# A change to a kernel

A Trainium2 kernel in raw Bass. Each change is traced through the code before it is run; then its result is given, and at the end why.

## The kernel

This version passes the check below. Parts that the changes do not touch are left out, as marked.

~~~python
from contextlib import ExitStack
import numpy as np
import concourse.bass as bass
from concourse import mybir
fp32 = mybir.dt.float32
fp32r = mybir.dt.float32r
ALU = mybir.AluOpType
ACT = mybir.ActivationFunctionType
AX = mybir.AxisListType.X
BATCH, SEQ, DIM = 64, 64, 256
ROWS = BATCH * SEQ
PART = 128
TILES = ROWS // PART
# ... lines 14 to 19 left out
        self.turn = k + c // 2
# ... lines 21 to 23 left out
def past(eng, sem, count):
    if not (isinstance(count, int) and count <= 0):
        eng.wait_ge(sem, count)
def hold(eng, sem, count, held):
    if not (isinstance(count, int) and count <= 0):
        eng.wait_ge(sem, count)
        if not isinstance(count, int):
# ... lines 31 to 37 stand in the diff
    def __init__(self):
        self.n = 0
    def one(self):
        self.n += 1
        return 1
class Router:
# ... lines 44 to 50 stand in the diff
        self.KC = DIM // PART
        self.pieces = max(GRP // 2, 1)
        self.router = sb("router", [PART, self.KC, EXPERTS])
        self.norm_w = sb("norm_w", [PART, self.KC]) if norm == "rms" else None
        self.tri, self.ones = sb("tri", [PART, PART]), sb("ones", [PART, PART])
        self.thr, self.order = sb("thr", [PART, TILES]), sb("order", [PART, 1])
# ... lines 57 to 62 stand in the diff
        self.wsum = sb("wsum", [PART, n])
        self.count, self.blocks_of = sb("count", [PART, EXPERTS]), sb("blocks_of", [PART, EXPERTS])
        self.run = [sb(f"run{i}", [PART, self.pad + EXPERTS]) for i in range(2)]
        self.base, self.ended, self.passed = sb("base", [PART, EXPERTS]), sb("ended", [PART, EXPERTS]), sb("passed", [PART, 1])
        self.kept, self.map_row = sb("kept", [PART, EXPERTS + n * EXPERTS]), sb("map_row", [1, self.blocks])
        self.slot = sb("slot", [PART, n, TOP], U32)[:] if slot is None else slot
        self.wk = sb("wk", [PART, n, TOP])[:] if wk is None else wk
        self.expert = sb("expert", [1, self.blocks], U32)[:] if expert is None else expert
# ... lines 71 to 76 stand in the diff
        self.passed_ready, self.map_ready, self.map_out = sem("passed"), sem("map"), sem("map_out")
        self.idx_ready, self.wk_ready, self.expert_ready = sem("idx"), sem("wk"), sem("expert")
        self.sent, self.saved = sem("sent"), sem("saved")
    def load(self, sp):
        c = self.c
        for dst, src in ((self.router, c[self.stage + "_router"]), (self.tri, c["moe_tri"]), (self.ones, c["moe_ones"]),
                         (self.thr, c["moe_thr"]), (self.order, c["moe_order"])):
            sp.dma_start(dst[:], src).then_inc(self.const_in, 16)
        if self.norm == "rms":
            sp.dma_start(self.norm_w[:], c[self.stage + "_norm_w"]).then_inc(self.const_in, 16)
# ... lines 87 to 92 left out
    def prepare(self, dve):
        dve.wait_ge(self.zeroed, 4)
        dve.wait_ge(self.const_in, 16 * (6 if self.norm == "rms" else 5))
        for k in range(self.KC if self.norm == "rms" else 0):
            dve.tensor_scalar(self.router[:, k, :], self.router[:, k, :], self.norm_w[:, k:k + 1], None, ALU.mult
                              ).then_inc(self.router_ready, 1)
    def spread(self, dve, g, row):
        stats, mv, var = self.stats, self.mv, self.var
        for t in range(self.GRP):
            dve.bn_stats(stats[:, t, :], row(self.GRP * g + t)).then_inc(self.stat, self.stat_ticks.one())
        dve.wait_ge(self.stat, self.stat_ticks.n)
        for t in range(self.GRP):
            dve.bn_aggr(mv[:, t, :], stats[:, t, :]).then_inc(self.stat, self.stat_ticks.one())
        dve.wait_ge(self.stat, self.stat_ticks.n)
        past(dve, self.rstd_ready, g)
        if self.norm == "layer":
            dve.tensor_scalar_add(var[:], mv[:, :, 1], EPS).then_inc(self.var_ready, 1)
        else:
            dve.tensor_tensor(var[:], mv[:, :, 0], mv[:, :, 0], ALU.mult).then_inc(self.stat, self.stat_ticks.one())
            dve.wait_ge(self.stat, self.stat_ticks.n)
            dve.tensor_tensor(var[:], var[:], mv[:, :, 1], ALU.add).then_inc(self.stat, self.stat_ticks.one())
            dve.wait_ge(self.stat, self.stat_ticks.n)
            dve.tensor_scalar_add(var[:], var[:], EPS).then_inc(self.var_ready, 1)
    def root(self, pool, g):
# ... lines 117 to 131 stand in the diff
            for k in range(self.KC):
                mm = pe.transpose(out[:, t * DIM + k * PART:t * DIM + (k + 1) * PART],
                                  self.rows[:, first + t, k * PART:(k + 1) * PART], ident)
        mm.then_inc(self.t_ready, 1)
    def keep_turned(self, act, n, src, ht):
        act.wait_ge(self.t_ready, n + 1)
        past(act, self.s_ready, n // self.pieces)
        act.activation(ht, src, ACT.Copy).then_inc(self.ht_ready, 1)
    def grade(self, pe, g, tiles, out, ht):
        if g == 0:
            pe.wait_ge(self.const_in, 16 * (6 if self.norm == "rms" else 5))
            past(pe, self.router_ready, self.KC if self.norm == "rms" else 0)
        pe.wait_ge(self.ht_ready, self.pieces * (g + 1))
        for t in range(tiles):
            for k in range(self.KC):
                mm = pe.matmul(out[:, t * self.EXPERTS:(t + 1) * self.EXPERTS], ht[:, t * DIM + k * PART:t * DIM + (k + 1) * PART],
                               self.router[:, k, :], start=(k == 0), stop=(k == self.KC - 1))
        mm.then_inc(self.s_ready, 1)
    def keep_scores(self, act, g, tiles, src):
        if g == 0:
            act.wait_ge(self.zeroed, 4)
        act.wait_ge(self.s_ready, g + 1)
        act.activation(self.score[:, g * tiles:(g + 1) * tiles, 0:self.EXPERTS],
                       src.rearrange("p (t e) -> p t e", t=tiles), ACT.Copy).then_inc(self.score_out, 1)
    def choose(self, dve, first, tiles, graded):
        s = slice(first, first + tiles)
        E, route, ticks, top8, TOP = self.EXPERTS, self.route, self.ticks, self.top8, self.TOP
        dve.wait_ge(self.score_out, graded)
        for t in range(first, first + tiles):
            dve.max(top8[:, t, :], self.score[:, t, 0:E]).then_inc(route, ticks.one())
        dve.wait_ge(route, ticks.n)
        dve.memset(top8[:, s, TOP:8], LOWEST).then_inc(route, ticks.one())
        dve.tensor_tensor(self.weight[:, s, :], self.score[:, s, 0:E], top8[:, s, 0:1].to_broadcast([PART, tiles, E]), ALU.subtract
                          ).then_inc(self.shifted, 1)
        dve.wait_ge(route, ticks.n)
        for t in range(first, first + tiles):
            dve.match_replace(self.left[:, t, :], top8[:, t, :], self.score[:, t, :], MARK).then_inc(route, ticks.one())
        dve.wait_ge(route, ticks.n)
        dve.tensor_tensor(self.picked[:, s, :], self.left[:, s, 0:E], self.score[:, s, 0:E], ALU.not_equal
                          ).then_inc(route, ticks.one())
    def tally(self, dve):
        dve.wait_ge(self.route, self.ticks.n)
        dve.tensor_reduce(self.count[:], self.picked[:].rearrange("p t e -> p e t"), AX, ALU.add).then_inc(self.count_ready, 1)
    def rank(self, pe, out):
        E, n = self.EXPERTS, self.n
        pe.wait_ge(self.count_ready, 1)
        pe.matmul(out[:, 0:E], self.ones[:], self.count[:], start=True, stop=True)
        ranks = out[:, E:E + n * E].rearrange("p (t e) -> p t e", e=E)
        mm = pe.matmul(ranks, self.tri[:], self.picked[:], start=True, stop=False)
        for t in range(n - 1):
            mm = pe.matmul(ranks[:, t + 1:, :], self.ones[:], self.picked[:, t:t + 1, :].to_broadcast([PART, n - 1 - t, E]),
                           start=False, stop=(t == n - 2))
        mm.then_inc(self.rank_ready, 1)
    def keep_ranks(self, act, src):
        act.wait_ge(self.rank_ready, 1)
        act.activation(self.kept[:], src[:, 0:self.EXPERTS * (self.n + 1)], ACT.Copy).then_inc(self.rank_out, 1)
    def place(self, dve):
        E, n, route, ticks, run, pad = self.EXPERTS, self.n, self.route, self.ticks, self.run, self.pad
# ... lines 190 to 219 left out
    def map_blocks(self, pe, out, ident):
        pe.wait_ge(self.passed_ready, 1)
        pe.matmul(out[0:1, 0:self.blocks], self.passed[:], ident[:, 0:self.blocks], start=True, stop=True).then_inc(self.map_ready, 1)
    def keep_map(self, act, src):
        act.wait_ge(self.map_ready, 1)
        act.activation(self.map_row[:], src[0:1, 0:self.blocks], ACT.Copy).then_inc(self.map_out, 1)
    def exps(self, act, stretches):
        act.wait_ge(self.shifted, stretches)
        act.activation(self.weight[:], self.weight[:], ACT.Exp).then_inc(self.exp_ready, 1)
    def weigh(self, dve):
        E, n, route, ticks, weight, wsum = self.EXPERTS, self.n, self.route, self.ticks, self.weight, self.wsum
# ... lines 231 to 251 left out
    def send(self, pool, first, last):
        to = self.c["moe_rows"][self.h]
        if first == 0:
            pool.wait_ge(self.idx_ready, 1)
        for n in range(first, min(last, self.n * self.TOP)):
            t, k = divmod(n, self.TOP)
            pool.indirect_dma_start(
                out=to, out_offset=bass.IndirectOffsetOnAxis(ap=self.slot[:, t, k:k + 1], axis=0),
                in_=self.rows[:, t, :], in_offset=None, bounds_check=self.blocks * PART - 1, oob_is_err=False
            ).then_inc(self.sent, 16)
# ... lines 262 to 266 left out
    def leave(self, sp):
        sp.wait_ge(self.idx_ready, 1)
        sp.dma_start(self.out[0], self.slot).then_inc(self.saved, 16)
        sp.wait_ge(self.wk_ready, self.TOP)
        sp.dma_start(self.out[1], self.wk).then_inc(self.saved, 16)
        sp.wait_ge(self.expert_ready, 1)
        sp.dma_start(self.out[2], self.expert).then_inc(self.saved, 16)
    def finish(self, sp):
        sp.wait_ge(self.saved, 48)
        sp.wait_ge(self.sent, 16 * self.n * self.TOP)
CLEAR = 768
CLEARS = (16, 11)
def stage_softmax_attention(nc, x_in, x_out, ctx, c):
# ... lines 280 to 286 stand in the diff
    with st:
        w_in = sb("w_in", [PART, 5, PART])
        w_out = sb("w_out", [PART, PART])
        cos_t, sin_t = sb("cos", [PART, 2 * T]), sb("sin", [PART, 2 * T])
        cols = sb("cols", [PART, 8])
        ident_f, ident = sb("ident_f", [PART, PART]), sb("ident", [PART, PART], fp32r)
        gate, shift = sb("gate", [PART, 1]), sb("shift", [PART, 1])
# ... lines 294 to 296 left out
        stats, mv = sb("stats", [PART, 6]), sb("mv", [PART, 2])
        var_eps, rstd = sb("var_eps", [PART, 1]), sb("rstd", [PART, 1])
# ... lines 299 to 309 left out
        rsum, on = sb("rsum", [PART, T]), sb("on", [PART, 2, T])
        y, xo = sb("y", [PART, 2, T]), sb("xo", [PART, KEEP, T])
        turned = sb("turned", [PART, T])
        route = Router(nc, st, "soft", "moe0", 0, c, 8, 2, "layer", 1)
        ps = lambda n, w: st.enter_context(nc.psum_tensor("soft_" + n, [PART, w], fp32))
# ... lines 315 to 319 left out
        const_in, zeroed, gate_ready, shift_ready = sem("const_in"), sem("zeroed"), sem("gate"), sem("shift")
        ident_ready, rep_init, bias_mm = sem("ident"), sem("rep_init"), sem("bias_mm")
        x_in_s, c_in_s = ([sem(f"{n}{i}") for i in range(RING // LOAD)] for n in ("x", "c"))
        stats_ready, var_ready, rstd_ready, xn_ready = sem("stats"), sem("var"), sem("rstd"), sem("xn")
# ... lines 324 to 331 left out
        y_ready, xo_ready = sem("y"), sem("xo")
# ... lines 333 to 338 left out
        routed = lambda n: 0 <= n < ROUTED
        RANK = ROUTED + 6
# ... lines 341 to 343 left out
        with nc.Block() as block:
# ... lines 345 to 349 left out
                def load(m):
                    past(sp, xo_ready, LOAD * (m - 3))
                    past(sp, v_ready, LOAD * (m - 3))
                    at = slice(LOAD * (m % 4), LOAD * (m % 4) + LOAD)
                    for buf, src, done in ((xt, x_in, x_in_s), (ct, ctx, c_in_s)):
                        sp.dma_start(buf[:, at, :], src[LOAD * m:LOAD * (m + 1)].rearrange("t p d -> p t d")
                                     ).then_inc(done[m % 4], 16)
# ... lines 357 to 393 left out
            def _(pool):
# ... lines 395 to 404 left out
                for i in every:
# ... lines 406 to 419 left out
                    if live(t):
                        pool.wait_ge(o_out, GROUPS * (t + 1))
# ... lines 422 to 428 left out
                    if live(n):
# ... lines 430 to 435 left out
                        pool.tensor_tensor(parts[:, n % 2, 0:4:2, :], roped[:].rearrange("p (n t) -> p n t", n=2),
                                           parts[:, n % 2, 1:4:2, :].bitcast(fp32), ALU.subtract).then_inc(lo_ready, 1)
                    if live(t):
# ... lines 439 to 449 stand in the diff
                act.wait_ge(zeroed, 6)
                act.activation(gate[:], cols[:, 6:7], ACT.Tanh).then_inc(gate_ready, 1)
                act.activation(rep[:].rearrange("p s g t -> p (s g) t"),
                               roped[:].unsqueeze(1).to_broadcast([PART, 4 * GROUPS, 2 * T]),
                               ACT.Identity, bias=cols[:, 5:6]).then_inc(rep_init, 1)
# ... lines 455 to 460 left out
                def keep(t, g):
                    if live(t):
                        act.wait_ge(pv_done, GROUPS * t + g + 1)
                        if g == 0:
                            past(act, pack_in[t % 2], PACK * (t // 2))
                        act.activation(o_raw[:, t % 2, g, :], p_o[g % 2][:, 0:T], ACT.Copy).then_inc(o_out, 1)
                for i in every:
# ... lines 468 to 481 left out
                    if live(n):
                        past(act, peak_in[n % 2], 64 * (n // 2))
                        act.activation(peak[0:HEADS, n % 2, :], p_x[0][0:HEADS, T:2 * T], ACT.Copy).then_inc(peak_ready, 1)
                    n = i + 3
                    if live(n):
                        past(act, pv_done, GROUPS * (n - 3))
                        act.activation(vaug[:, n % 4, :, :, 0:KC].rearrange("p c h k -> p (c h) k"),
                                       p_x[0][:, 0:T].rearrange("p (n k) -> p n k", k=KC), ACT.Copy).then_inc(vaug_ready, 1)
# ... lines 490 to 495 stand in the diff
                        route.keep_ranks(act, p_x[0])
                        route.exps(act, ROUTED // STRETCH)
                    if i == RANK + 1:
                        route.keep_map(act, p_x[0])
# ... lines 500 to 506 left out
                    if live(t):
                        act.wait_ge(wo_ready, t + 1)
                        if t == 0:
                            act.wait_ge(shift_ready, 1)
                        past(act, xo_ready, t - 1)
                        act.activation(y[:, t % 2, :], p_x[1][:, 0:T], ACT.Identity, bias=shift[:], scale=gate[:]
                                       ).then_inc(y_ready, 1)
            @block.vector
            def _(dve):
# ... lines 516 to 546 left out
                for i in every:
                    new = i + 5
                    maxima(i, 0)
                    if live(new):
# ... lines 551 to 556 left out
                        dve.tensor_scalar_add(var_eps[:], mv[:, 1:2], EPS).then_inc(var_ready, 1)
# ... lines 558 to 566 left out
                    if live(new):
                        dve.wait_ge(rstd_ready, new + 1)
                        past(dve, qkrot_ready, new - 1)
                        dve.tensor_scalar(xn[:, new % 2, :], xt[:, new % RING, :], mv[:, 0:1], rstd[:],
                                          ALU.subtract, ALU.mult).then_inc(xn_ready, 1)
# ... lines 572 to 578 stand in the diff
                    if i == RANK - 1:
                        route.tally(dve)
                    if i == RANK + 1:
                        route.place(dve)
# ... lines 583 to 590 left out
            def _(pe):
                pe.wait_ge(const_in, 16 * NCONST)
                pe.matmul(p_x[0][:, 0:8], w_out[:], cols[:], start=True, stop=True).then_inc(bias_mm, 1)
                pe.wait_ge(ident_ready, 1)
                pe.wait_ge(shift_ready, 1)
                def weigh(i, k):
                    if not live(i):
                        return
                    g, rows = pair(k)
                    if k == 0:
                        pe.wait_ge(peak_in[i % 2], 64 * (i // 2 + 1))
                    past(pe, prob_ready, PAIRS * i + k)
                    for sc in range(HALF):
                        at = T + sc * PART
                        for h, j in enumerate(rows):
                            of = slice(32 * j, 32 * j + SPLIT + 1)
                            mm = pe.matmul(p_b[:, (2 * h + sc) * T:(2 * h + sc + 1) * T],
                                           rep[of, i % 4, g, at:at + PART], rep[of, i % 4, g, 0:T], start=True, stop=True)
                    mm.then_inc(b_ready, 1)
                def score(i, at):
# ... lines 611 to 613 left out
                    g, rows = pair(k ^ 1)
# ... lines 615 to 714 left out
def _tables():
# ... lines 716 to 721 left out
    of = _rows() % 8
    return {"sa_cos": np.concatenate([cos8[of] * s, cos8[of]], 1).astype(f),
            "sa_sin": np.concatenate([sin8[of] * s, sin8[of]], 1).astype(f)}
def _layout_softmax_attention(a):
    f = np.float32
    perm = np.arange(64).reshape(8, 2, 4)[:, ::-1].reshape(64)
    rows = _rows()
# ... lines 729 to 744 left out
    cols[:, 7] = np.tile(bv, 2)[rows]
    return {"sa_w_in": w_in, "sa_w_out": w_out, "sa_cols": cols}
CHUNK = 512
CHUNKS = ROWS // CHUNK
# ... lines 749 to 755 stand in the diff
    PARTS = len(COUNT)
    FIRST = [sum(COUNT[:h]) for h in range(PARTS)]
    tiles_of = lambda h: range(FIRST[h], FIRST[h] + COUNT[h])
    NEW = COUNT[1]
    GRP = 4
    GROUPS = NEW // GRP
    BLOCKS = [moe_blocks(n, EXPERTS, TOP) for n in COUNT]
    START = [sum(BLOCKS[:h]) for h in range(PARTS)]
    ALL = sum(BLOCKS)
    part_of = lambda b: max(h for h in range(PARTS) if START[h] <= b)
    SLOTS = [n * PART for n in BLOCKS]
    W2 = 2 * HIDDEN
    RAWS = 2 if MC == 1 else 4
    st = ExitStack()
    sem = lambda n: nc.alloc_semaphore(f"{name}_{n}")
    xs_rows = c["moe_rows"]
    ys_rows = [nc.dram_tensor(f"{name}_ys_rows{h}", (SLOTS[h], DIM), fp32, kind="Internal").ap() for h in range(PARTS)]
    with st:
        def sb(n, s, d=fp32, of=st):
            return of.enter_context(nc.sbuf_tensor(f"{name}_{n}", s, d))
# ... lines 776 to 787 stand in the diff
        xd = sb("xd", [PART, SUMS, DIM])
        if 2 * TOP + SUMS < NEW:
            sb("gap", [PART, (NEW - 2 * TOP - SUMS) * DIM])
        sk = sb("sk", [PART, SUMS, DIM]) if norm == "rms" else None
        ident = sb("ident", [PART, PART])
        g_col, gate = sb("g_col", [PART, 1]), sb("gate", [PART, 1])
        wk, slot_id = sb("wk", [PART, TILES, TOP]), sb("slot_id", [PART, TILES, TOP], U32)
        expert_of = sb("expert_of", [1, ALL], U32)
        new = slice(FIRST[1], TILES)
        route = Router(nc, st, name, name, 1, c, EXPERTS, TOP, norm, GRP, slot_id[:, new, :], wk[:, new, :], expert_of[:, START[1]:], x_new)
        bank = lambda n: st.enter_context(nc.psum_tensor(f"{name}_{n}", [PART, CHUNK], fp32))
        p_t, p_gu, p_at, p_y = ([bank(f"{n}{i}") for i in range(2)] for n in ("pt", "pgu", "pat", "py"))
        const_in, gate_ready, table_in = sem("const_in"), sem("gate"), sem("table")
        x_in_s = [sem(f"x{g}") for g in range(GROUPS)]
        raw_in = [sem(f"raw{i}") for i in range(RAWS)]
        down_in, whi_ready, wlo_ready, gated = sem("down"), sem("whi"), sem("wlo"), sem("gated")
# ... lines 804 to 806 left out
        at_mm, at_ready, y_mm, y_ready = sem("at_mm"), sem("at"), sem("y_mm"), sem("y")
        ys_out = [sem(f"ys{i}") for i in range(3)]
        yg_in = [sem(f"yg{i}") for i in range(2)]
# ... lines 810 to 815 stand in the diff
        with nc.Block() as block:
            @block.sync
            def _(sp):
                def load_w(e):
                    past(sp, wlo_ready, e - RAWS + 1)
# ... lines 821 to 842 stand in the diff
                    if b == START[1]:
                        sp.wait_ge(route.sent, 16 * NEW * TOP)
                    past(sp, xt_mm, b - 2)
# ... lines 846 to 868 left out
                behind = [t for t in (combined_behind(b) for b in range(ALL)) if t is not None]
# ... lines 870 to 881 left out
            def _(pool):
# ... lines 883 to 898 left out
                pool.wait_ge(table_in, 48)
                pool.wait_ge(route.sent, 16 * NEW * TOP)
                fetch(0)
                fetch(1)
            @block.scalar
# ... lines 904 to 915 stand in the diff
                        act.activation(w_hi[:, e, :, :], raw[:, e % RAWS, :, :], ACT.Copy).then_inc(whi_ready, KC)
                    else:
# ... lines 918 to 932 stand in the diff
                        past(act, gu_mm, b + 1)
                        act.activation(xt_hi[:, b % 2, :, :], p_t[b % 2][:, 0:DIM].rearrange("p (k t) -> p k t", k=KC),
                                       ACT.Copy).then_inc(xhi_ready, 1)
# ... lines 936 to 939 left out
                                       ).then_inc(silu_ready, 1)
                    if 0 <= b < ALL:
                        act.wait_ge(at_mm, b + 1)
# ... lines 943 to 948 stand in the diff
                        h, at_ = part_of(n), (n - START[part_of(n)]) * PART
                        act.dma_start(ys_rows[h][at_:at_ + PART], ys[:, n % 3, :]
                                      ).then_inc(ys_out[n % 3], 16)
# ... lines 952 to 963 stand in the diff
                        if norm == "layer":
                            op = dve.tensor_tensor(w_lo[:, e, k, :], raw[:, e % RAWS, k, :], w_hi[:, e, k, :].bitcast(fp32), ALU.subtract)
                        else:
# ... lines 967 to 989 stand in the diff
                    row = xd[:, t % SUMS, :]
                    for k in range(TOP):
                        past(dve, added, sums.n if k else 0)
# ... lines 993 to 998 left out
                    if norm == "rms":
                        dve.wait_ge(added, sums.n)
                        dve.scalar_tensor_tensor(out=row, in0=row, scalar=gate[:], in1=sk[:, t % SUMS, :],
                                                 op0=ALU.mult, op1=ALU.add).then_inc(final, 1)
                dve.wait_ge(table_in, 48)
                dve.wait_ge(gate_ready, 1)
                for b in range(-2, ALL + 1):
                    if b + 2 < ALL:
                        dve.wait_ge(xhi_ready, b + 3)
                        past(dve, gu_mm, b + 1)
                        dve.tensor_tensor(xt_lo[:, b % 2, :, :], p_t[b % 2][:, 0:DIM].rearrange("p (k t) -> p k t", k=KC),
                                          xt_hi[:, b % 2, :, :].bitcast(fp32), ALU.subtract).then_inc(xlo_ready, 1)
                    if 0 <= b + 1 < ALL:
                        dve.wait_ge(silu_ready, b + 2)
                        past(dve, at_mm, b)
                        dve.tensor_tensor(act_f[:, (b + 1) % 2, :], silu[:, (b + 1) % 2, :],
                                          p_gu[(b + 1) % 2][:, HIDDEN:W2], ALU.mult).then_inc(act_ready, 1)
                    if b >= 1:
                        n = b - 1
# ... lines 1018 to 1023 stand in the diff
                for t in range(sum(combined_behind(b) is not None for b in range(ALL)), TILES):
                    combine(t)
# ... lines 1026 to 1043 stand in the diff
                    for k in range(KC):
                        mm = pe.transpose(p_t[b % 2][:, k * PART:(k + 1) * PART], xs[:, b % 3, k * PART:(k + 1) * PART],
                                          ident[:])
                    mm.then_inc(xt_mm, 1)
# ... lines 1048 to 1057 left out
                def turn_act(b):
                    pe.wait_ge(act_ready, b + 1)
                    past(pe, at_ready, b - 1)
                    for m in range(MC):
                        mm = pe.transpose(p_at[b % 2][:, m * PART:(m + 1) * PART],
# ... lines 1063 to 1069 stand in the diff
                                       w_d[:, bass.ds(e, 1), m, :].rearrange("p a d -> p (a d)"),
                                       start=(m == 0), stop=(m == MC - 1))
                    mm.then_inc(y_mm, 1)
                owner = {}
                for b in range(-2, ALL + 1):
                    if b + 2 < ALL:
# ... lines 1076 to 1081 stand in the diff
                    if 0 <= b < ALL:
# ... lines 1083 to 1088 stand in the diff
    col = lambda v: np.full((128, 1), v, f)
    return {"ident": np.eye(128, dtype=f),
            "moe_tri": np.triu(np.ones((128, 128), f), 1), "moe_ones": np.ones((128, 128), f),
# ... lines 1092 to 1096 left out
def stage_linear_attention(nc, x_in, x_out, ctx, c):
    KC, TPC, HEADS, HC, F = 2, CHUNK // PART, 16, 16, 64
    PAIRS, HALF = HEADS // 2, 4
    E = HC + 1
    WQ, WK, WV, WFQ, WFK, WEND = 0, 512, 1024, 1536, 2048, 2560
    st = ExitStack()
    sb = lambda n, s, d=fp32: st.enter_context(nc.sbuf_tensor(f"la_{n}", s, d))
    sem = lambda n: nc.alloc_semaphore(f"la_{n}")
    with st:
# ... lines 1106 to 1108 left out
        ident, cols, mask = sb("ident", [PART, PART]), sb("cols", [PART, 8]), sb("mask", [PART, TILES])
        bv, bo = sb("bv", [PART, DIM]), sb("bo", [PART, DIM])
        gate, half_neg = sb("gate", [PART, 1]), sb("half_neg", [PART, TPC])
        rows = sb("rows", [PART, 2, 2, TPC, DIM])
        stats, mv = sb("stats", [PART, TPC, 6]), sb("mv", [PART, TPC, 2])
        var_eps, rstd = sb("var_eps", [PART, TPC]), sb("rstd", [PART, TPC])
# ... lines 1115 to 1122 left out
        on, o_t = sb("on", [PART, 2, DIM]), sb("o_t", [PART, 2, DIM])
        xr, y, xo = sb("xr", [PART, 2, DIM]), sb("y", [PART, DIM]), sb("xo", [PART, 2, DIM])
        bank = lambda n: st.enter_context(nc.psum_tensor(f"la_{n}", [PART, CHUNK], fp32))
        p_t, p_k, p_v, p_kv, p_q, p_y = (bank(n) for n in ("ptt", "pk", "pv", "pkv", "pq", "py"))
        p_p = [bank(f"pp{i}") for i in range(2)]
        const_in, zeroed, gate_ready = sem("const_in"), sem("zeroed"), sem("gate")
        whi_ready, wlo_ready = sem("whi"), sem("wlo")
        in_s = [sem(f"in{i}") for i in range(2)]
        xr_s = [sem(f"xr{i}") for i in range(2)]
        stat, var_ready, rstd_ready, hn_ready = sem("stat"), sem("var"), sem("rstd"), sem("hn")
# ... lines 1133 to 1137 left out
        ot_mm, ot_ready, y_mm, y_ready, xo_ready = sem("ot_mm"), sem("ot"), sem("y_mm"), sem("y"), sem("xo")
# ... lines 1139 to 1167 left out
                def load(ch):
                    for k, src in enumerate((x_in, ctx)):
                        sp.dma_start(rows[:, ch.slot, k, :, :],
                                     src[bass.ds(ch.n * TPC, TPC)].rearrange("t p d -> p t d")).then_inc(in_s[ch.slot], 16)
# ... lines 1172 to 1432 left out
    wq, wk, wv, wo = (np.asarray(a[f"L1_xattn_W{n}"]) for n in "qkvo")
# ... lines 1434 to 1450 left out
QHEADS, KVHEADS, HD, RQ = 32, 8, 64, 4
def stage_causal_attention(nc, x_in, z_out, c):
    KC, PAIRS, TPC, M5 = 2, 4, CHUNK // PART, RQ + 1
    PIECE = 1024
    ZB = 3
    WQ, WK, WV, WO, WEND = 0, 4096, 5120, 6144, 10240
    PIECES = WEND // PIECE
    UNITS = CHUNKS * PAIRS
    STEPS = 2 * UNITS
    SPC = 2 * PAIRS
    st = ExitStack()
    sb = lambda n, s, d=fp32: st.enter_context(nc.sbuf_tensor(f"ca_{n}", s, d))
    sem = lambda n: nc.alloc_semaphore(f"ca_{n}")
    with st:
        w_hi, w_lo = (sb(n, [PART, WEND], fp32r) for n in ("w_hi", "w_lo"))
        ident, ident_r = sb("ident", [PART, PART]), sb("ident_r", [PART, PART], fp32r)
# ... lines 1467 to 1470 left out
        stats, mv = sb("stats", [PART, TPC, 6]), sb("mv", [PART, TPC, 2])
        var_eps, rstd = sb("var_eps", [PART, TPC]), sb("rstd", [PART, TPC])
# ... lines 1473 to 1477 left out
        RAWS = 2 * M5 * CHUNK // PIECE
# ... lines 1479 to 1484 left out
        route = Router(nc, st, "ca", "moe1", 0, c, 16, 4, "rms", TPC)
        bank = lambda n, w=1: st.enter_context(nc.psum_tensor(f"ca_{n}", [PART, w * CHUNK], fp32))
        p_s, p_p, p_t = bank("ps", 2), bank("pp"), bank("p_t")
        p_o, p_y = [bank(f"po{i}") for i in range(2)], [bank(f"py{i}") for i in range(2)]
        const_in, zeroed, const_r = sem("const_in"), sem("zeroed"), sem("const_r")
        raw_in = [sem(f"raw{i}") for i in range(RAWS)]
        whi_ready, wlo_ready = sem("whi"), sem("wlo")
        x_loaded = [sem(f"x{i}") for i in range(ZB)]
        stat, square, var_ready, rstd_ready = sem("stat"), sem("square"), sem("var"), sem("rstd")
# ... lines 1494 to 1499 left out
        s_ready, top_ready, sm_ready, prob_ready = sem("s"), sem("top"), sem("sm"), sem("prob")
        sum_ready, rsum_ready, pn_ready = sem("sum"), sem("rsum"), sem("pn")
        pt_mm, pt_ready = sem("pt_mm"), sem("pt")
        pv_ready, othi_ready, otlo_ready = sem("pv"), sem("othi"), sem("otlo")
        y_ready, zn_ready = sem("y"), sem("zn")
# ... lines 1505 to 1511 stand in the diff
        def scaled(n):
            out, at = [], n * PIECE
            while at < (n + 1) * PIECE:
# ... lines 1515 to 1534 left out
        def routing(n, place):
            ch, j = step_of(n)
            return ch - 1 if j == place and 0 <= ch - 1 < ROUTED else None
        RANK = SPC * (ROUTED + 1)
        routed_row = lambda r: lambda t: z[:, r % ZB, t - TPC * r, :]
        with nc.Block() as block:
# ... lines 1541 to 1588 left out
            def _(pool):
# ... lines 1590 to 1601 left out
                for n in steps:
# ... lines 1603 to 1613 left out
                    for place, norm in ((2, 1), (3, 2)):
                        new = fresh(n, place)
                        if new is not None:
                            root(new, norm)
                    for u, m in now[1:]:
# ... lines 1619 to 1625 stand in the diff
                for n in range(PIECES):
                    act.wait_ge(raw_in[n % RAWS], 16 * (n // RAWS + 1))
                    cuts = scaled(n)
                    for i, (lo, hi, k) in enumerate(cuts):
                        op = act.activation(w_hi[:, n * PIECE + lo:n * PIECE + hi], raw[n % RAWS][:, lo:hi], ACT.Copy,
                                            scale=1.0 if k is None else norm_w[:, k:k + 1])
                        if i == len(cuts) - 1:
                            op.then_inc(whi_ready, 1)
                def fetch(u, m):
# ... lines 1635 to 1638 left out
                    act.activation(q_f[:, p % 2, :], p_p[:], ACT.Copy).then_inc(qf_ready, 1)
# ... lines 1640 to 1998 left out
    scale = f(1 / np.sqrt(HD))
    mask = np.tile(np.where(np.tril(np.ones((64, 64), bool)), 0, -1e30).astype(f), (2, 1))
    wq, wk, wv, wo = (np.asarray(a[f"L1_ffn_w{n}"]) for n in "qkvo")
# ... lines 2002 to 2042 left out
~~~

## The check

Each version is built for the chip and then run in the instruction-level simulator with its race detector on. The run must end, and the outputs must be finite and agree with the reference within bounds. A version can fail by a data race, a semaphore race, a deadlock, NaN or inf, wrong values, a read of memory that it has not written, or a refusal by the build. The simulator fills memory that was never written with NaN and refuses most reads of bytes that still belong to an earlier tile.

## Change 1, to the kernel above

~~~diff
--- before.py
+++ after.py
@@ -31,7 +31,7 @@
             eng.sem_inc(held, 1)
 LOWEST, MARK = -3.0e38, -3.2e38
 U32 = mybir.dt.uint32
-MOE_TILES = (20, 12)
+MOE_TILES = {"moe0": (16, 16), "moe1": (20, 12)}
 def moe_blocks(tiles, experts, top):
     return (tiles * PART * top - experts) // PART + experts
 class Ticks:
@@ -44,7 +44,7 @@
     def __init__(self, nc, st, name, stage, h, c, EXPERTS, TOP, norm, GRP, slot=None, wk=None, expert=None, rows=None):
         sb = lambda n, s, d=fp32: st.enter_context(nc.sbuf_tensor(f"{name}_r_{n}", s, d))
         sem = lambda n: nc.alloc_semaphore(f"{name}_r_{n}")
-        n = MOE_TILES[h]
+        n = MOE_TILES[stage][h]
         self.n, self.h, self.c, self.stage, self.EXPERTS, self.TOP, self.norm, self.GRP = n, h, c, stage, EXPERTS, TOP, norm, GRP
         self.blocks = moe_blocks(n, EXPERTS, TOP)
         self.pad = EXPERTS // 2
@@ -57,6 +57,7 @@
         self.rows = sb("rows", [PART, n, DIM]) if rows is None else rows
         self.stats, self.mv = sb("stats", [PART, GRP, 6]), sb("mv", [PART, GRP, 2])
         self.var, self.rstd, self.half_neg = sb("var", [PART, GRP]), sb("rstd", [PART, GRP]), sb("half_neg", [PART, GRP])
+        self.shift = sb("shift", [PART, GRP])
         self.score, self.left = sb("score", [PART, n, EXPERTS + 8]), sb("left", [PART, n, EXPERTS + 8])
         self.top8 = sb("top8", [PART, n, 8])
         self.weight, self.picked, self.key = (sb(x, [PART, n, EXPERTS]) for x in ("weight", "picked", "key"))
@@ -71,6 +72,7 @@
         self.stat_ticks, self.ticks = Ticks(), Ticks()
         self.const_in, self.zeroed, self.router_ready = sem("const_in"), sem("zeroed"), sem("router_ready")
         self.stat, self.var_ready, self.rstd_ready, self.row_ready = sem("stat"), sem("var"), sem("rstd"), sem("row")
+        self.shift_ready = sem("shift")
         self.t_ready, self.ht_ready, self.s_ready, self.score_out = sem("t"), sem("ht"), sem("s"), sem("score_out")
         self.route, self.shifted, self.exp_ready = sem("route"), sem("shifted"), sem("exp")
         self.count_ready, self.rank_ready, self.rank_out = sem("count"), sem("rank"), sem("rank_out")
@@ -117,15 +119,23 @@
         pool.wait_ge(self.var_ready, g + 1)
         past(pool, self.row_ready, self.GRP * g)
         pool.tensor_tensor(self.rstd[:], self.var[:], self.half_neg[:], ALU.pow).then_inc(self.rstd_ready, 1)
-    def scale(self, eng, g, row):
-        eng.wait_ge(self.rstd_ready, g + 1)
+    def centre(self, dve, g):
+        dve.wait_ge(self.rstd_ready, g + 1)
+        past(dve, self.row_ready, self.GRP * g)
+        dve.scalar_tensor_tensor(out=self.shift[:], in0=self.mv[:, :, 0], scalar=-1.0, in1=self.rstd[:],
+                                 op0=ALU.mult, op1=ALU.mult).then_inc(self.shift_ready, 1)
+    def scale(self, act, g, row):
+        if self.norm == "layer":
+            act.wait_ge(self.shift_ready, g + 1)
+        else:
+            act.wait_ge(self.rstd_ready, g + 1)
         for i in range(self.GRP):
             t = self.GRP * g + i
             if self.norm == "layer":
-                eng.tensor_scalar(self.rows[:, t, :], row(t), self.mv[:, i, 0:1], self.rstd[:, i:i + 1],
-                                  ALU.subtract, ALU.mult).then_inc(self.row_ready, 1)
+                act.activation(self.rows[:, t, :], row(t), ACT.Identity, scale=self.rstd[:, i:i + 1], bias=self.shift[:, i:i + 1]
+                               ).then_inc(self.row_ready, 1)
             else:
-                eng.activation(self.rows[:, t, :], row(t), ACT.Copy, scale=self.rstd[:, i:i + 1]).then_inc(self.row_ready, 1)
+                act.activation(self.rows[:, t, :], row(t), ACT.Copy, scale=self.rstd[:, i:i + 1]).then_inc(self.row_ready, 1)
     def turn(self, pe, first, tiles, out, ident):
         pe.wait_ge(self.row_ready, first + tiles)
         for t in range(tiles):
@@ -280,7 +290,7 @@
     HEADS, GROUPS, KC, T, HALF, PAIRS = 16, 4, 8, 256, 2, 8
     SPLIT = 3 * KC
     LOAD, RING, KEEP = 4, 16, 4
-    ROUTED, STRETCH, SENDS = MOE_TILES[0], 4, 6
+    ROUTED, STRETCH, SENDS = MOE_TILES["moe0"][0], 4, 4
     st = ExitStack()
     sb = lambda n, s, d=fp32: st.enter_context(nc.sbuf_tensor("soft_" + n, s, d))
     sem = lambda n: nc.alloc_semaphore("soft_" + n)
@@ -439,11 +449,11 @@
                         pool.wait_ge(rsum_ready, t + 1)
                         past(pool, wo_ready, t - 1)
                         pool.tensor_tensor(on[:, t % 2, :], packed[:, t % 2, :], rsum[:], ALU.mult).then_inc(on_ready, 1)
-                    if i > RANK + 1:
+                    if RANK + 1 < i < TILES:
                         if i == RANK + 2:
                             pool.wait_ge(cleared[0], 16 * CLEARS[0])
                         route.send(pool, SENDS * (i - RANK - 2), SENDS * (i - RANK - 1))
-                route.send(pool, SENDS * (TILES + 1 - RANK), 2 * ROUTED)
+                route.send(pool, SENDS * (TILES - RANK - 2), 2 * ROUTED)
             @block.scalar
             def _(act):
                 act.wait_ge(const_in, 16 * NCONST)
@@ -490,6 +500,8 @@
                     exp(i, 6)
                     keep(i, 1)
                     exp(i, 7)
+                    if routed(i - 4):
+                        route.scale(act, i - 4, lambda t: xo[:, t % KEEP, :])
                     if routed(i - 5):
                         route.keep_turned(act, i - 5, p_x[0][:, 0:T], turned[:])
                     if i == RANK:
@@ -572,7 +584,7 @@
                     maxima(i, 5)
                     maxima(i, 6)
                     if routed(i - 4):
-                        route.scale(dve, i - 4, lambda t: xo[:, t % KEEP, :])
+                        route.centre(dve, i - 4)
                     maxima(i, 7)
                     if routed(i - 6) and (i - 5) % STRETCH == 0:
                         route.choose(dve, i - 5 - STRETCH, STRETCH, i - 5)
@@ -749,7 +761,7 @@
 def stage_experts(nc, name, x_in, x_out, w_gate, w_up, w_down, c, EXPERTS, HIDDEN, TOP, norm, skip=None):
     KC = DIM // PART
     MC = HIDDEN // PART
-    COUNT = MOE_TILES
+    COUNT = MOE_TILES[name]
     EVERY = TOP // 2
     SUMS = 6 // EVERY
     STORE_LAG, LOAD_LAG = 4, 5
@@ -776,12 +788,12 @@
         w_hi, w_lo = (sb(n, [PART, EXPERTS, KC, W2], fp32r) for n in ("w_hi", "w_lo"))
         with ExitStack() as early:
             raw = sb("raw", [PART, RAWS, KC, W2], of=early)
-            ht = sb("ht", [PART, GRP * DIM], of=early)
         w_d = sb("w_d", [PART, EXPERTS, MC, DIM])
         xs, ys = sb("xs", [PART, 3, DIM]), sb("ys", [PART, 3, DIM])
         xt_hi, xt_lo = (sb(n, [PART, 2, KC, PART], fp32r) for n in ("xt_hi", "xt_lo"))
         silu, act_f = (sb(n, [PART, 2, HIDDEN]) for n in ("silu", "act_f"))
         at = sb("at", [PART, 2, MC, PART])
+        ht = sb("ht", [PART, GRP * DIM])
         with ExitStack() as early:
             x_new = sb("x_new", [PART, NEW, DIM], of=early)
         yg = sb("yg", [PART, 2, TOP, DIM])
@@ -810,6 +822,11 @@
         xd_in = [sem(f"xd{i}") for i in range(SUMS)]
         added, final = sem("added"), sem("final")
         stored = [sem(f"stored{i}") for i in range(SUMS)]
+        UNDER = RAWS * KC * W2 // (MC * DIM)
+        behind = lambda b, first: next((g for g in range(GROUPS) if b == first + 3 * g), None)
+        MEASURE, SCALE, TURN, GRADE, CHOOSE = 0, 1, 2, 4, 5
+        RANK = CHOOSE + 3 * GROUPS
+        PLACE, MAP, WEIGH = RANK + 1, RANK + 3, RANK + 5
         def combined_behind(b):
             t, rest = divmod(b - START[1] - 6, EVERY)
             return t if rest == 0 and 0 <= t < COUNT[0] and b < ALL else None
@@ -821,22 +838,26 @@
                     for at_, w in ((0, w_gate), (HIDDEN, w_up)):
                         sp.dma_start(raw[:, e % RAWS, :, at_:at_ + HIDDEN], w[e].rearrange("(k p) h -> p k h", p=PART)
                                      ).then_inc(raw_in[e % RAWS], 16)
+                def load_down(e):
+                    sp.dma_start(w_d[:, e, :, :], w_down[e].rearrange("(k p) h -> p k h", p=PART)).then_inc(down_in, 16)
+                for e in range(RAWS):
+                    load_w(e)
+                sp.dma_start(ident[:], c["ident"]).then_inc(const_in, 16)
+                sp.dma_start(g_col[:], c[name + "_g"]).then_inc(const_in, 16)
+                route.load(sp)
+                for dst, src in zip((slot_id[:, 0:COUNT[0], :], wk[:, 0:COUNT[0], :], expert_of[:, 0:BLOCKS[0]]), c[name + "_tables"]):
+                    sp.dma_start(dst, src).then_inc(table_in, 16)
+                for e in range(RAWS, EXPERTS):
+                    load_w(e)
+                for e in range(UNDER, EXPERTS):
+                    load_down(e)
                 for g in range(GROUPS):
                     at_ = FIRST[1] + GRP * g
                     sp.dma_start(x_new[:, GRP * g:GRP * (g + 1), :], x_in[at_:at_ + GRP].rearrange("t p d -> p t d")
                                  ).then_inc(x_in_s[g], 16)
-                sp.dma_start(ident[:], c["ident"]).then_inc(const_in, 16)
-                sp.dma_start(g_col[:], c[name + "_g"]).then_inc(const_in, 16)
-                route.load(sp)
-                for e in range(EXPERTS):
-                    load_w(e)
-                for dst, src in zip((slot_id[:, 0:COUNT[0], :], wk[:, 0:COUNT[0], :], expert_of[:, 0:BLOCKS[0]]), c[name + "_tables"]):
-                    sp.dma_start(dst, src).then_inc(table_in, 16)
                 sp.wait_ge(wlo_ready, EXPERTS)
-                for e in range(EXPERTS):
-                    if e == RAWS * KC * W2 // (MC * DIM):
-                        sp.wait_ge(route.s_ready, GROUPS)
-                    sp.dma_start(w_d[:, e, :, :], w_down[e].rearrange("(k p) h -> p k h", p=PART)).then_inc(down_in, 16)
+                for e in range(UNDER):
+                    load_down(e)
                 def load_rows(b):
                     h = part_of(b)
                     n = b - START[h]
@@ -904,12 +925,6 @@
             def _(act):
                 act.wait_ge(const_in, 32)
                 act.activation(gate[:], g_col[:], ACT.Tanh).then_inc(gate_ready, 1)
-                for g in range(GROUPS):
-                    if norm == "rms":
-                        route.scale(act, g, lambda t: x_new[:, t, :])
-                    for i in range(2):
-                        route.keep_turned(act, 2 * g + i, p_t[i][:], ht[:, 2 * i * DIM:2 * (i + 1) * DIM])
-                    route.keep_scores(act, g, GRP, p_y[g % 2][:, 0:GRP * EXPERTS])
                 def high(e):
                     act.wait_ge(raw_in[e % RAWS], 32 * (e // RAWS + 1))
                     if norm == "layer":
@@ -918,15 +933,24 @@
                         for k in range(KC):
                             act.activation(w_hi[:, e, k, :], raw[:, e % RAWS, k, :], ACT.Copy, scale=route.norm_w[:, k:k + 1]
                                            ).then_inc(whi_ready, 1)
-                high(0)
-                high(1)
-                route.keep_ranks(act, p_gu[0])
-                high(2)
-                high(3)
-                route.keep_map(act, p_at[0])
-                route.exps(act, GROUPS)
-                for e in range(4, EXPERTS):
+                for e in range(EXPERTS):
                     high(e)
+                def routing(b):
+                    g = behind(b, SCALE)
+                    if g is not None:
+                        route.scale(act, g, lambda t: x_new[:, t, :])
+                    for i in range(2):
+                        g = behind(b, TURN + i)
+                        if g is not None:
+                            route.keep_turned(act, 2 * g + i, p_y[b % 2][:], ht[:, 2 * i * DIM:2 * (i + 1) * DIM])
+                    g = behind(b, GRADE)
+                    if g is not None:
+                        route.keep_scores(act, g, GRP, p_y[b % 2][:, 0:GRP * EXPERTS])
+                    if b == RANK:
+                        route.keep_ranks(act, p_y[b % 2])
+                        route.exps(act, GROUPS)
+                    if b == MAP:
+                        route.keep_map(act, p_y[b % 2])
                 for b in range(-2, ALL + 2):
                     if b + 2 < ALL:
                         act.wait_ge(xt_mm, b + 3)
@@ -943,6 +967,7 @@
                         past(act, y_mm, b - 1)
                         act.activation(at[:, b % 2, :, :], p_at[b % 2][:, 0:HIDDEN].rearrange("p (m t) -> p m t", m=MC),
                                        ACT.Copy).then_inc(at_ready, 1)
+                    routing(b)
                     if b >= 2:
                         n = b - 2
                         act.wait_ge(y_ready, n + 1)
@@ -952,12 +977,6 @@
             @block.vector
             def _(dve):
                 sums = Ticks()
-                route.prepare(dve)
-                for g in range(GROUPS):
-                    dve.wait_ge(x_in_s[g], 16)
-                    route.spread(dve, g, lambda t: x_new[:, t, :])
-                    if norm == "layer":
-                        route.scale(dve, g, lambda t: x_new[:, t, :])
                 def low(e):
                     for k in range(KC):
                         dve.wait_ge(whi_ready, KC * e + k + 1)
@@ -967,23 +986,29 @@
                             op = dve.scalar_tensor_tensor(out=w_lo[:, e, k, :], in0=raw[:, e % RAWS, k, :], scalar=route.norm_w[:, k:k + 1],
                                                           in1=w_hi[:, e, k, :].bitcast(fp32), op0=ALU.mult, op1=ALU.subtract)
                     op.then_inc(wlo_ready, 1)
-                for g in range(GROUPS):
-                    route.choose(dve, GRP * g, GRP, g + 1)
-                route.tally(dve)
-                low(0)
-                low(1)
-                route.place(dve)
-                low(2)
-                low(3)
-                route.weigh(dve)
-                for e in range(4, EXPERTS):
+                for e in range(EXPERTS):
                     low(e)
-                if norm == "layer":
-                    dve.wait_ge(table_in, 48)
-                    dve.wait_ge(gate_ready, 1)
-                    dve.wait_ge(route.wk_ready, TOP)
-                    dve.tensor_scalar(wk[:], wk[:], gate[:], None, ALU.mult).then_inc(gated, 1)
-                    dve.wait_ge(gated, 1)
+                route.prepare(dve)
+                def routing(b):
+                    g = behind(b, MEASURE)
+                    if g is not None:
+                        dve.wait_ge(x_in_s[g], 16)
+                        route.spread(dve, g, lambda t: x_new[:, t, :])
+                        if norm == "layer":
+                            route.centre(dve, g)
+                    g = behind(b, CHOOSE)
+                    if g is not None:
+                        route.choose(dve, GRP * g, GRP, g + 1)
+                        if g == GROUPS - 1:
+                            route.tally(dve)
+                    if b == PLACE:
+                        route.place(dve)
+                    if b == WEIGH:
+                        route.weigh(dve)
+                        if norm == "layer":
+                            dve.wait_ge(route.wk_ready, TOP)
+                            dve.tensor_scalar(wk[:], wk[:], gate[:], None, ALU.mult).then_inc(gated, 1)
+                            dve.wait_ge(gated, 1)
                 def combine(t):
                     dve.wait_ge(xd_in[t % SUMS], (32 if norm == "rms" else 16) * (t // SUMS + 1))
                     dve.wait_ge(yg_in[t % 2], 16 * TOP * (t // 2 + 1))
@@ -1018,6 +1043,7 @@
                         dve.wait_ge(y_mm, n + 1)
                         past(dve, ys_out[n % 3], 16 * (n // 3))
                         dve.tensor_copy(ys[:, n % 3, :], p_y[n % 2][:, 0:DIM]).then_inc(y_ready, 1)
+                    routing(b)
                     t = combined_behind(b)
                     if t is not None:
                         combine(t)
@@ -1026,18 +1052,37 @@
             @block.tensor
             def _(pe):
                 pe.wait_ge(const_in, 32)
-                for g in range(GROUPS):
+                pe.wait_ge(wlo_ready, EXPERTS)
+                pe.wait_ge(table_in, 48)
+                def routing(b):
+                    bank = p_y[b % 2]
                     for i in range(2):
-                        past(pe, route.ht_ready, 2 * (g - 1) + i + 1)
-                        route.turn(pe, GRP * g + 2 * i, 2, p_t[i], ident[:])
-                    past(pe, route.score_out, g - 1)
-                    route.grade(pe, g, GRP, p_y[g % 2], ht)
-                route.rank(pe, p_gu[0])
-                route.map_blocks(pe, p_at[0], ident)
-                pe.wait_ge(wlo_ready, EXPERTS)
-                pe.wait_ge(down_in, 16 * EXPERTS)
-                pe.wait_ge(table_in, 48)
-                pe.wait_ge(route.expert_ready, 1)
+                        g = behind(b, TURN + i)
+                        if g is not None:
+                            past(pe, y_ready, b - 1)
+                            route.turn(pe, GRP * g + 2 * i, 2, bank, ident[:])
+                    g = behind(b, GRADE)
+                    if g is not None:
+                        past(pe, y_ready, b - 1)
+                        route.grade(pe, g, GRP, bank, ht)
+                    if b == RANK:
+                        past(pe, y_ready, b - 1)
+                        route.rank(pe, bank)
+                    if b == MAP:
+                        past(pe, y_ready, b - 1)
+                        route.map_blocks(pe, bank, ident)
+                def routed(b):
+                    for i in range(2):
+                        g = behind(b, TURN + i)
+                        if g is not None:
+                            pe.wait_ge(route.ht_ready, 2 * g + i + 1)
+                    g = behind(b, GRADE)
+                    if g is not None:
+                        pe.wait_ge(route.score_out, g + 1)
+                    if b == RANK:
+                        pe.wait_ge(route.rank_out, 1)
+                    if b == MAP:
+                        pe.wait_ge(route.map_out, 1)
                 def turn_rows(b):
                     pe.wait_ge(xs_in[b % 3], 16 * (b // 3 + 1))
                     past(pe, xlo_ready, b - 1)
@@ -1063,7 +1108,10 @@
                                           act_f[:, b % 2, m * PART:(m + 1) * PART], ident[:])
                     mm.then_inc(at_mm, 1)
                 def down(b, e):
+                    if b == 0:
+                        pe.wait_ge(down_in, 16 * EXPERTS)
                     pe.wait_ge(at_ready, b + 1)
+                    routed(b)
                     past(pe, y_ready, b - 1)
                     for m in range(MC):
                         mm = pe.matmul(p_y[b % 2][:, 0:DIM], at[:, b % 2, m, :],
@@ -1076,6 +1124,8 @@
                         turn_rows(b + 2)
                     if 0 <= b + 1 < ALL:
                         n = b + 1
+                        if n == START[1]:
+                            pe.wait_ge(route.expert_ready, 1)
                         owner[n % 3] = pe.value_load(expert_of[0:1, n:n + 1],
                                                      min_val=0, max_val=EXPERTS - 1)
                         up(n, owner[n % 3])
@@ -1083,6 +1133,7 @@
                         turn_act(b)
                     if b >= 1:
                         down(b - 1, owner[(b - 1) % 3])
+                    routing(b)
 def _layout_experts(a):
     f = np.float32
     block = lambda w: np.ascontiguousarray(np.asarray(w).reshape(2, 128, -1).transpose(1, 0, 2))
@@ -1505,7 +1556,7 @@
         stored = [sem(f"stored{i}") for i in range(2)]
         NCONST = 7
         route.tables(nc)
-        ROUTED = MOE_TILES[0] // TPC
+        ROUTED = MOE_TILES["moe1"][0] // TPC
         SENDS = 5
         def step_of(n):
             return n // SPC, n % SPC
@@ -1619,7 +1670,7 @@
                         add(u, m)
                     if n > RANK + 1:
                         route.send(pool, SENDS * (n - RANK - 2), SENDS * (n - RANK - 1))
-                route.send(pool, SENDS * (STEPS + 2 - RANK - 2), 4 * MOE_TILES[0])
+                route.send(pool, SENDS * (STEPS + 2 - RANK - 2), 4 * MOE_TILES["moe1"][0])
             @block.scalar
             def _(act):
                 act.wait_ge(const_in, 16 * NCONST)
~~~

### Trace

1. The diff, hunk by hunk.
- `MOE_TILES` becomes a dict: moe0 (16, 16), moe1 (20, 12). `n`, `COUNT` and both `ROUTED` index it.
- Router: new `shift` [PART, GRP] and semaphore `shift_ready`; new `centre` on Vector; `scale` moves wholly to Scalar.
- Attention stage: `SENDS` 6 to 4, new send ranges, `route.scale(act, ...)` after `exp(i, 7)`, and `route.centre` on Vector.
- Experts SBUF: `ht` leaves the region under `w_d` and gets its own place.
- Experts: `UNDER`, `behind` and the schedule constants.
- Sync queue: `load_w` for the first RAWS experts comes first, then `ident`, `g_col`, `route.load`, tables, the rest of the weights, `w_d` from UNDER on, `x_new`, and the rest of `w_d` after `wlo_ready`.
- Scalar: routing leaves the front and `high(e)` runs first; `routing(b)` is in the block loop.
- Vector: `low(e)` runs first, then `route.prepare`, then `routing(b)` in the loop.
- Tensor: routing uses `p_y[b % 2]`, with `routed(b)` waits in `down`.
- Causal stage: dict indexing only.

2. Counts for moe0. `moe_blocks(16, 8, 2)` = 4088 // 128 + 8 = 39, so 4992 slots. For moe1: 10224 // 128 + 16 = 95 (12160 slots), and 6128 // 128 + 16 = 63 (8064 slots). `CLEARS` 16 and 11 times 768 give 12288 and 8448, which cover these. The allocation of `moe_rows` is left out.

3. Sends in the first stage. RANK = 22, TILES = 32. Trip i=24 sends 0..3, i=28 sends 16..19, i=31 sends 28..31. The tail call is send(32, 32), an empty range. That is 32 transfers, equal to `n * TOP`. Closed.

4. Does `centre` overwrite `shift` under a reader? It waits for `row_ready` at `GRP * g`, so every row of the previous group is done. `rstd` is guarded the same way in `root`. The operand `mv[:, :, 0]` was written before `var_ready`, hence before `rstd_ready`. The next `bn_aggr` comes behind a wait on `stat` for the `bn_stats` that follow `centre` on Vector. `shift` and `rstd` slices are legal [P, 1] operands for ACTIVATE. Closed.

5. Could Scalar read `xo[:, t % KEEP]` after tile t+4 replaces it? `centre` for t+1 waits for `row_ready >= t + 1`, before any tile that far ahead. For t=15, `choose` at i=21 waits for `score_out >= 16`, which follows the transpose, which follows `row_ready`. The lines that write `xo` are left out, and with them the exact trip; nothing printed contradicts the order. Whether Vector waits on a late Scalar `y` before `centre` also rests on left-out lines.

6. PSUM in the experts loop. At trip b the routing bank is `p_y[b % 2]`, last used by block b-2. `past(pe, y_ready, b - 1)` means blocks 0..b-2 are copied out. `down(b, ...)`, one trip later, runs `routed(b)` and waits for `ht_ready`, `score_out`, `rank_out` or `map_out`. Tensor work falls at b = 3g+2, 3g+3, 3g+4, so no trip holds two pieces. The last grade is at 3*GROUPS+1 and RANK = 3*GROUPS+5. Closed.

7. Cyclic waits. g=0: spread and centre at b=0, scale at 1, turns at 2 and 3, grade at 4, choose at 5. Each consumer trip is no earlier than its producer's. In moe0 GROUPS = 4: RANK 17, PLACE 18, MAP 20, WEIGH 22, START[1] 39. In moe1 GROUPS = 3: RANK 14, WEIGH 19, START[1] 95. `expert_ready` is awaited at n == START[1], after the map. No cycle in the printed lines.

8. `w_d` over `raw`. With MC = 1, raw holds 2*2*256 = 1024 elements per partition and UNDER = 1024 / 256 = 4. With MC = 2, it holds 4*2*512 = 4096 and UNDER = 4096 / 512 = 8. Experts from UNDER on begin exactly past `raw`; `ht` no longer sits there, so the dropped `s_ready` wait is not needed. Lower experts follow `wlo_ready >= EXPERTS`. `x_new` lies past `w_d`, which is at least as long as `raw`. Closed.

9. `x_new` shares bytes with `yg` and `xd`. The pool waits for `route.sent` before `fetch(0)`, and Sync waits for it at `b == START[1]`; `xd` serves combines from START[1]+6 on. HIDDEN is not printed, so the space total cannot be formed; `ht` adds 4 KiB to it.

10. What waits left with the block removed from the front of Scalar? Before, Scalar ran `route.scale(act, g, ...)` first. It waited for `rstd_ready`, which followed `var_ready`, which followed `route.prepare(dve)` and its `dve.wait_ge(self.const_in, 16 * 6)`. That chain placed the arrival of `route.norm_w` before `high(0)`.

11. Scalar now runs `act.wait_ge(const_in, 32)`, the gate activation, then `high(0)`. `const_in` here is the stage's own semaphore, raised only by `ident` and `g_col`. `high(0)` waits for `raw_in[0] >= 32`, raised by the two halves of expert 0's weights. In the rms branch it then reads `scale=route.norm_w[:, k:k + 1]`.

12. Who writes `norm_w`? `route.load(sp)`, as its sixth DMA, on `route.const_in`. It is issued after `load_w(0..RAWS-1)`, `ident` and `g_col`. Does arrival of another DMA imply its arrival? Neither awaited transfer is later than it in issue order. The Trainium skill's page "DMA: Bandwidth & Descriptors" says that completion is not FIFO per issuing engine and that only the full completion count means that all data has landed. So nothing orders the `norm_w` write before Scalar's read.

13. Does Vector repair it? `low(0)` waits for `whi_ready >= 1` and reads `route.norm_w[:, k:k + 1]` as its scalar. `route.prepare(dve)`, holding the only `route.const_in` wait on Vector, now follows every `low(e)`. Vector has the same unordered read. `high` and `low` are printed whole in their rms branches, with no hidden wait between.

14. Is the branch taken? The causal stage builds its router for moe1 with "rms", and `stage_experts` has both branches; moe1's `norm` must match for its second half. In moe0 ("layer") the weights are split without `norm_w`, so that stage is untouched.

15. Weighing. The counts, banks, overlays and new `shift` guards close. The moe1 expert stage reads `norm_w` on Scalar and Vector while its DMA may be in flight, with no semaphore path on any schedule. The bytes may also be stale or NaN at that time, but the unordered pair itself is certain and is what the race detector should report. The forecast is a data race on `norm_w`.

Verdict before the run: it fails with a data race (chance of passing: 6 in 100).

### Result

The version failed with a data race.

~~~text
RaceCondition: Single-core race (core 0)
READ(moe1_r_norm_w) without proper synchronization with prior op WRITE(moe1_r_norm_w) that updates moe1_r_const_in to 96, but this READ only waited on moe1_r_const_in >= 0 since its last clear or decrement (368 increments before that are not counted). The prior op is SDMA packets on HWDGE queue of SP (qSPDynamicHW) engines 0,1,2,3,4,5,6,7,8,9,10,11,12,13,14,15 (#1605 on engine 0).
Prior Instruction I-34363 :  SP DMACopy out=[dt.float32@moe1_r_norm_w_set:[[2, 128], [1, 2]]] in=[dt.float32@in_moe1_norm_w_set:[[2, 128], [1, 2]]] queue=qSPDynamicHW mode=Copy oob_is_err=True cce_op=AluOpType.bypass single_packet=False ant_dge_precooked=True  update:S[moe1_r_const_in]+=16
Current Instruction I-35484 : ACT Activation wait:S[moe1_raw0]>=32 out=[dt.float32r@moe1_w_hi_set:[[16384, 128], [1, 512]]] in=[dt.float32@moe1_raw_set:[[4096, 128], [1, 512]], 0, dt.float32@moe1_r_norm_w_set:[[2, 128], [1, 1]], 0] func=ActivationFunctionType.Copy  update:S[moe1_whi]++1
~~~

## Trying a fix

Steps 12 and 13 found it: the ACT Activation of `high(0)` reads `moe1_r_norm_w`, whose write brings `moe1_r_const_in` to 96, after waiting only for `moe1_raw0` at 32. Scalar needs its own wait; Vector needs `prepare` before `low`.

~~~diff
--- before.py
+++ after.py
@@ -934,4 +934,6 @@
                             act.activation(w_hi[:, e, k, :], raw[:, e % RAWS, k, :], ACT.Copy, scale=route.norm_w[:, k:k + 1]
                                            ).then_inc(whi_ready, 1)
+                if norm == "rms":
+                    act.wait_ge(route.const_in, 16 * 6)
                 for e in range(EXPERTS):
                     high(e)
@@ -987,7 +989,7 @@
                                                           in1=w_hi[:, e, k, :].bitcast(fp32), op0=ALU.mult, op1=ALU.subtract)
                     op.then_inc(wlo_ready, 1)
+                route.prepare(dve)
                 for e in range(EXPERTS):
                     low(e)
-                route.prepare(dve)
                 def routing(b):
                     g = behind(b, MEASURE)
~~~

All six constant DMAs must reach 96 before Scalar or Vector reads `norm_w`. Sync issues them before any weight load that waits for `wlo_ready`, so the new waits add no printed cycle. `prepare` also waits for `zeroed`, as it did at the front before change 1; its producer is likely still early. No bytes are added. The main risk is a second fault in the moved routing or in left-out Pool lines, hidden by this early race. Chance of passing: 84 in 100.

The patched version passed the check.

The pass confirms that the two hunks together close the race; the patched version was not run on a chip. "after waiting only for `moe1_raw0` at 32" is false: Scalar had also waited for the stage's own `const_in` at 32. The Scalar wait is the cure. `low` waits for `whi_ready`, so with that wait in place Vector's reads are ordered too, and "Vector needs `prepare` before `low`" is false; the second hunk, not tested alone, gives up weight splitting ahead of `prepare`, also in moe0. The early `zeroed` was a guess.

## Why change 1 failed

A DMA's own full completion count shows that its data has landed, and the counts of DMAs issued before it do not; completion is not FIFO per issuing engine. The Trainium skill's DMA page says that only the full count means landed data and that completion is not FIFO, and the detector reported this read, which had no such wait. Before the change, the `rstd_ready` wait that led back to `route.prepare(dve)` protected Scalar, and `prepare` itself protected Vector. A chip could therefore scale weights by stale bytes (not run).

The trace in hindsight. Steps 10 to 13 decided it, and they hold. Recounted: 39, 95 and 63 blocks; 32 sends; `RANK` 17 and 14 in the expert stages; `UNDER` 4 and 8. The message settles step 14's assumption that moe1 takes the rms branch, and its 4096-element `raw` row and 512-wide `w_hi` slice fit step 8's case MC = 2. Step 5 rested on left-out lines for the reuse of `xo`, step 2 on the unseen size of `moe_rows`, and step 9 formed no space total. The patched version leaves those places alone, and its pass in the simulator raises no objection there. The second read that step 13 named, in `low`, is not in the message; in the patched version it comes after `route.prepare(dve)`.

To carry over. When a block is moved later on an engine's queue, list the semaphore waits that it carried, directly or through another engine, and check that each access in the code now ahead of it is still ordered without them. For a constant loaded by DMA, a wait on the DMA's own semaphore, for the full count of all the DMAs that share it, made there or on an engine that it waits for, is enough; the count of a DMA issued before it is not.
